# A change to a kernel

A Trainium2 kernel in raw Bass. Each change is traced through the code before it is run; then its result is given, and at the end why.

## The inputs

From the reference program:

~~~python
kernel_name = 'mk_prb_d2_jaxref_r8_49e8df'
~~~

The reference program's inputs, by name, type and shape:

~~~text
L0_attn_x: float32 [16, 256, 128]
L0_attn_Wqkv: float32 [384, 128]
L0_attn_Wout: float32 [128, 128]
L0_ffn_wg: float32 [128, 8]
L0_ffn_W: float32 [8, 128, 128]
L0_ffn_b: float32 [8, 128]
L1_attn_Wqkv: float32 [384, 128]
L1_attn_bqkv: float32 [384]
L1_attn_Wout: float32 [128, 128]
L1_attn_bout: float32 [128]
L1_attn_Wgate: float32 [128, 128]
L1_attn_bgate: float32 [128]
L1_attn_pos_bias: float32 [38, 16]
L1_ffn_gate_w: float32 [128, 8]
L1_ffn_gate_b: float32 [8]
L1_ffn_w1: float32 [8, 128, 512]
L1_ffn_b1: float32 [8, 512]
L1_ffn_w2: float32 [8, 512, 128]
L1_ffn_b2: float32 [8, 128]
L1_ffn_ws1: float32 [128, 512]
L1_ffn_bs1: float32 [512]
L1_ffn_ws2: float32 [512, 128]
L1_ffn_bs2: float32 [128]
~~~

## The kernel

This version passes the check below. Parts that the changes do not touch are left out, as marked.

~~~python
from contextlib import ExitStack
import concourse.bass as bass
from concourse import mybir
F32 = mybir.dt.float32
BF16 = mybir.dt.bfloat16
I32 = mybir.dt.int32
ALU = mybir.AluOpType
ACT = mybir.ActivationFunctionType
AX = mybir.AxisListType
P = 128
B, T, D = 16, 256, 128
H, DK = 16, 8
# ... lines 13 to 15 left out
SC = ST * P
# ... lines 17 to 20 left out
HROWS = 48
# ... lines 22 to 25 left out
BLK = 64
NB = T // BLK
PAIRS = H // 2
# ... lines 29 to 32 left out
PAIR_BLOCKS = ((0, 0), (1, T), (3, 2 * T - BLK))
RANK_BLOCKS = ((3, 0), (2, T), (0, 2 * T - BLK))
# ... lines 35 to 37 left out
LINE = T + BLK
HID = 512
HC = HID // P
SLOTS = 2 * P
BLOCKS = 2 * B * T // SLOTS + E
# ... lines 43 to 47 left out
def build(nc, x, wqkv0, wout0, wg0, w_exp0, b_exp0, wqkv1, bqkv1, wout1, bout1, wgate1, bgate1, pos_bias,
          gate_w, gate_b, w1, b1, w2, b2, ws1, bs1, ws2, bs2, out):
    scr_q = nc.dram_tensor("scr_q", (2, P, PAIRS * SC), BF16, kind="Internal").ap()
    scr_k = nc.dram_tensor("scr_k", (2, P, PAIRS * SC), BF16, kind="Internal").ap()
# ... lines 52 to 56 left out
    with ctx:
        def sb(name, shape, dt=F32):
            return ctx.enter_context(nc.sbuf_tensor(name, shape, dt))
        def sem(name):
            return ctx.enter_context(nc.semaphore(name))
# ... lines 62 to 66 left out
        two_ident = sb("two_ident", [P, BLK], BF16)
# ... lines 68 to 78 left out
        TW = PAIRS * T
        tables = sb("tables", [P, 4 * TW])
        key_table = tables[:, 0:TW].rearrange("p (a c) -> p a c", a=PAIRS)
        query_parts = tables[:, TW:2 * TW].bitcast(BF16).rearrange("p (h a c) -> p h a c", h=2, a=PAIRS)
        turned_key = tables[:, TW:2 * TW].rearrange("p (a c) -> p a c", a=PAIRS)
        turned_query = tables[:, 2 * TW:3 * TW].rearrange("p (a c) -> p a c", a=PAIRS)
# ... lines 85 to 89 left out
                block_bufs[name, u] = tables[:, at:at + width]
                at += width
        picked = tables[:, 0:2 * NT * D].rearrange("p (t k d) -> p t k d", k=2, d=D)
        ws1_sb = sb("ws1_sb", [P, HID])
        ws2_sb = sb("ws2_sb", [P, HC, D])
        pbT = sb("pbT", [H, len(OFFSETS)])
        lines = tables[0:H, 0:2 * LINE].rearrange("h (a c) -> h a c", a=2)
        slot0 = sb("slot0", [P, E])
        steps16 = sb("steps16", [P, B * T // SLOTS])
        numbers = sb("numbers", [P, BLOCKS])
        filled = sb("filled", [P, E])
        totals_last = sb("totals_last", [P, E])
        n_blocks = sb("n_blocks", [P, E])
        ends = [sb(f"ends{i}", [P, E]) for i in range(2)]
        block_e = sb("block_e", [P, BLOCKS])
        block_at = sb("block_at", [P, BLOCKS], I32)
        slots_at = sb("slots_at", [P, 2, NT], I32)
        slot0_of = sb("slot0_of", [P, E])
        token = sb("token", [P, NT])
        kept = sb("kept", [P, NT])
        gate0 = sb("gate0", [P, NT])
        slots0_at = sb("slots0_at", [P, NT], I32)
        slots0_from = sb("slots0_from", [P, NT], I32)
        xstat = sb("xstat", [P, SC])
        wraw = xstat[:].rearrange("p (c n) -> p c n", c=4)
        comb = sb("comb", [P, NT + ST, E])
        comb_s = sb("comb_s", [P, ST, E])
        combT = sb("combT", [4 * E + 2, P])
        acc = [sb(f"acc{i}", [P, ST, D]) for i in range(2)]
        spare = acc[0][:].rearrange("p t d -> p (t d)")
        passed = spare[:, 0:BLOCKS * E].rearrange("p (b e) -> p b e", e=E)
        many = spare[:, BLOCKS * E:BLOCKS * E + E * (B * T // SLOTS)].rearrange("p (e n) -> p e n", e=E)
        routes = sb("routes", [P, 3 * NT * E])
        rt = [routes[:, i * NT * E:(i + 1) * NT * E].rearrange("p (t e) -> p t e", e=E) for i in range(3)]
        rt += [xstat[:, i * NT * E:(i + 1) * NT * E].rearrange("p (t e) -> p t e", e=E) for i in range(2)]
        wraw1 = routes[:, 0:5 * P].rearrange("p (c n) -> p c n", c=5)
        rs = [sb(f"rs{i}", [P, NT]) for i in range(4)]
        eg = [sb(f"eg{u}", [P, SC]) for u in range(3)]
        brow = eg[0][0:E * HC + HC + 4, 0:P]
        unused = sb("unused", [P, 9])
        granules = sb("granules", [P, UNITS * 16])
        smax = sb("smax", [P, NB, PAIRS])
        mrest = sb("mrest", [P, NB, PAIRS])
        mparts = sb("mparts", [P, NB, 3, PAIRS], BF16)
        mT = sb("mT", [3 * PAIRS, 2, T], BF16)
        wT0 = sb("wT0", [P, 4, P])
        wv0 = sb("wv0", [P, P + E])
        stats = sb("stats", [P, NT, 6])
        moments = sb("moments", [P, NT, 2])
        var_eps = sb("var_eps", [P, NT])
        minus_half = sb("minus_half", [P, NT])
        rstd0 = sb("rstd0", [P, NT])
        newton = sb("newton", [P, NT])
        rstd = sb("rstd", [P, NT])
        shift = sb("shift", [P, NT])
        XNT = sb("XNT", [P, NS * SC])
        parts = {}
        for w in "qk":
            parts[w] = sb(f"{w}_parts", [P, 3, SC], BF16)
        rest = {w: sb(f"{w}_rest", [P, SC]) for w in "qk"}
        qs = [sb(f"qs{u}", [P, PAIRS, SC], BF16) for u in range(2)]
        ks = [sb(f"ks{u}", [P, PAIRS, SC], BF16) for u in range(2)]
        vals = [sb(f"vals{u}", [P, NB, PAIRS, VW]) for u in range(VB)]
        wide_all = sb("wide_all", [P, UNITS * 1024])
        wide = [wide_all[:, a:b] for a, b in ((0, HC * SLOTS), (HC * SLOTS, 2 * HC * SLOTS), (2 * HC * SLOTS, 2 * HC * SLOTS + HC * SC))]
        probs = [wide_all[:, i * 1024:(i + 1) * 1024] for i in range(UNITS)]
        heads_T = sb("heads_T", [P, 2, T // 32, 32])
        rden = sb("rden", [P, T // 32, 2, 2])
        divided = sb("divided", [P, T // 32, 2, 2, DK])
        ungated = heads_T[:, 0].rearrange("p q r -> p (q r)")
        heads = sb("heads", [P, T])
        psS = [ctx.enter_context(nc.psum_tensor(f"psS{i}", [P, 2, 512], F32)) for i in range(2)]
        psN = [ctx.enter_context(nc.psum_tensor(f"psN{i}", [P, 512], F32)) for i in range(2)]
        psA = ctx.enter_context(nc.psum_tensor("psA", [P, 512], F32))
        psB = ctx.enter_context(nc.psum_tensor("psB", [P, 512], F32))
        x_first, x_second, x_rest, x_last = sem("x_first"), sem("x_second"), sem("x_rest"), sem("x_last")
        w_in, wt_ps, wt_done, consts = sem("w_in"), sem("wt_ps"), sem("wt_done"), sem("consts")
        stat_done, mom_done, var_done, pow_done = sem("stat_done"), sem("mom_done"), sem("var_done"), sem("pow_done")
        newt, xn_done, xn_turned, xnT_done = sem("newt"), sem("xn_done"), sem("xn_turned"), sem("xnT_done")
        q_ps, k_ps, v_ps = sem("q_ps"), sem("k_ps"), sem("v_ps")
        hi_done, rest_done, mid_done, lo_done = sem("hi_done"), sem("rest_done"), sem("mid_done"), sem("lo_done")
        v_out, logits_out = sem("v_out"), sem("logits_out")
        scratch_in = sem("scratch_in")
        qk_in = [sem(f"qk_in{u}") for u in range(2)]
        scored, exp_done, clipped, weighed = sem("scored"), sem("exp_done"), sem("clipped"), sem("weighed")
        heads_turned, divided_done, ungated_done = sem("heads_turned"), sem("divided_done"), sem("ungated_done")
        rden_done, heads_done, out_ps, x_done = sem("rden_done"), sem("heads_done"), sem("out_ps"), sem("x_done")
        stored = [sem("stored0"), sem("stored1")]
        masks_done, ones_done = sem("masks_done"), sem("ones_done")
        late_in, later_in, wt1_ps, wt1_done = sem("late_in"), sem("later_in"), sem("wt1_ps"), sem("wt1_done")
        lines_done, lines_in = sem("lines_done"), sem("lines_in")
        key_table_in, query_table_in, pos_in = sem("key_table_in"), sem("query_table_in"), sem("pos_in")
        key_done, query_high, query_low = sem("key_done"), sem("query_high"), sem("query_low")
        cap_done, m_in = sem("cap_done"), sem("m_in")
        routing, loc_ps, route_exp, comb_done = sem("routing"), sem("loc_ps"), sem("route_exp"), sem("comb_done")
        counts_out = sem("counts_out")
        comb_s_done, combT_ps, combT_done = sem("comb_s_done"), sem("combT_ps"), sem("combT_done")
        bias_ps = sem("bias_ps")
        gate_ps, gate_read, eg_out = sem("gate_ps"), sem("gate_read"), sem("eg_out")
        ranked, maxed, neg_done, negT_ps, negT_done = sem("ranked"), sem("maxed"), sem("neg_done"), sem("negT_ps"), sem("negT_done")
        neg_step, lined, bias_added = sem("neg_step"), sem("lined"), sem("bias_added")
        combined, bias_step = sem("combined"), sem("bias_step")
        ONEHOT_AT, SHIFTED_AT, PLACED_AT, BOTH_AT, SECOND_AT, PLACED1_AT = 6, 7, 16, 38, 39, 46
        WT1 = 5
        LATE, LATER = 11, 16
        biased = sem("biased")
        slots_done, table_done = sem("slots_done"), sem("table_done")
        spare_in, slots_in = sem("spare_in"), sem("slots_in")
        x_in, w2_in, y_stored, picked_in = ([sem(f"{n}{u}") for u in range(2)] for n in ("x_in", "w2_in", "y_stored", "picked_in"))
        xb_turned, xb_done, b1_done, hidb_ps = sem("xb_turned"), sem("xb_done"), sem("b1_done"), sem("hidb_ps")
        gelub_done, yb_ps, yb_done, summed = sem("gelub_done"), sem("yb_ps"), sem("yb_done"), sem("summed")
        first_added = sem("first_added")
        slots0_done, slots0_in, b0_in = sem("slots0_done"), sem("slots0_in"), sem("b0_in")
        x0_in = [sem(f"x0_in{u}") for u in range(2)]
        y0_stored = [sem(f"y0_stored{u}") for u in range(2)]
        x0_turned, x0_done, y0_ps, y0_done = sem("x0_turned"), sem("x0_done"), sem("y0_ps"), sem("y0_done")
        logits_ps, normal_at = sem("logits_ps"), sem("normal_at")
        streamed = sem("streamed")
        yg_in = [sem(f"yg_in{u}") for u in range(2)]
        hid_ps, gelu_done, y_ps, y_used = sem("hid_ps"), sem("gelu_done"), sem("y_ps"), sem("y_used")
        block = ctx.enter_context(nc.Block())
        def steps(body, base=0):
            for s in range(base, base + NS):
                body(s, s == base, s == base + NS - 1)
        def weighed_by(n, i):
# ... lines 215 to 220 stand in the diff
            return XNT[:, step % NS * SC + start:step % NS * SC + start + width]
        def backward(t):
            return bass.AP(tensor=t.tensor, offset=t.offset + T - 1, ap=[t.ap[0], [T, PAIRS], [-1, T]])
        def group_of(step):
            if step >= NS:
                return len(GROUPS) + step - NS
            return [step in group for group in GROUPS].index(True)
        def group_tiles(step):
            steps_of = range(step - NS, step - NS + 1) if step >= NS else GROUPS[group_of(step)]
            return slice(steps_of[0] * ST, (steps_of[-1] + 1) * ST)
        def normal_tile(step, t):
            return XN[:, step % NS * ST + t, :]
        def spread_over(t, pattern):
            return bass.AP(tensor=t[:].tensor, offset=t[:].offset, ap=pattern)
        x0 = [acc[u][:].rearrange("p t d -> p (t d)") for u in range(2)]
        x0T = [eg[1 + u][:] for u in range(2)]
        y0 = [tables[:, 3 * TW + u * CAP:3 * TW + (u + 1) * CAP] for u in range(2)]
        x_tiles = x.rearrange("b (t p) d -> p (b t) d", p=P)
        @block.sync
        def _(sp):
            sp.dma_start(X[:, 0:ST, :], x_tiles[:, 0:ST, :]).then_inc(x_first, 16)
            sp.dma_start(pbT[:], pos_bias.rearrange("o h -> h o"), allow_slow_non_contiguous=True).then_inc(pos_in, 16)
            sp.dma_start(wraw[:, 0:3, :], wqkv0.rearrange("(c p) d -> p c d", p=P)).then_inc(w_in, 16)
            sp.dma_start(wraw[:, 3, :], wout0).then_inc(w_in, 16)
            sp.dma_start(wv0[:, P:P + E], wg0).then_inc(w_in, 16)
            sp.dma_start(X[:, ST:2 * ST, :], x_tiles[:, ST:2 * ST, :]).then_inc(x_second, 16)
            sp.dma_start(X[:, 2 * ST:4 * ST, :], x_tiles[:, 2 * ST:4 * ST, :]).then_inc(x_rest, 16)
            layer = [0]
            def late(dst, src):
                sp.dma_start(dst, src).then_inc(late_in, 16)
            def later(dst, src):
                sp.dma_start(dst, src).then_inc(later_in, 16)
            late(wraw1[:, 0:3, :], wqkv1.rearrange("(c p) d -> p c d", p=P))
            late(wraw1[:, 3, :], wout1)
            late(wraw1[:, 4, :], wgate1)
            for i in range(2):
                late(acc[i][:], w_exp0[4 * i:4 * i + 4].rearrange("e f h -> f e h"))
            late(brow[0:E * HC, :], b1.rearrange("e (c p) -> (e c) p", p=P))
            late(brow[E * HC:E * HC + HC, :], bs1.rearrange("(c p) -> c p", p=P))
            for c in range(2):
                sp.dma_start(brow[E * HC + HC + c:E * HC + HC + c + 1, :].rearrange("c (a d n) -> c a d n", a=2, d=DK),
                             bqkv1[c * P:(c + 1) * P].rearrange("(c n a d) -> c a d n", c=1, n=PAIRS, a=2),
                             allow_slow_non_contiguous=True).then_inc(late_in, 16)
            late(brow[E * HC + HC + 2:E * HC + HC + 3, :], bgate1.rearrange("(c p) -> c p", p=P))
            late(brow[E * HC + HC + 3:E * HC + HC + 4, :], bqkv1[2 * P:3 * P].rearrange("(c p) -> c p", p=P))
            x_rows = x.rearrange("b t d -> (b t) d")
            def fill_slots(first, rows):
                sp.dma_start(x_slots[first:first + rows, :].rearrange("(p a) d -> p (a d)", p=P),
                             x_rows[0:rows, :].rearrange("(p a) d -> p (a d)", p=P)).then_inc(spare_in, 16)
            fill_slots(0, B * T // 2)
            def spread(step):
                for n, i in ((0, 0), (1, 0), (0, 1), (0, 2), (1, 1), (1, 2)):
                    w, scr, done = "qk"[n], (scr_q, scr_k)[n], (hi_done, mid_done, lo_done)[i]
                    sp.wait_ge(done, 2 * step + n + 1)
                    first, copies, stride = PLACES[w][i]
                    for h2 in range(2):
                        sp.dma_start(bass.AP(tensor=scr.tensor,
                                             offset=scr.offset + (P * (step % 2) + BLK * h2 + DK * first) * PAIRS * SC,
                                             ap=[[SC, BLK], [DK * stride * PAIRS * SC, copies], [1, SC]]),
                                     bass.AP(tensor=parts[w][:].tensor,
                                             offset=parts[w][BLK * h2:BLK * (h2 + 1), i, :].offset,
                                             ap=[[3 * SC, BLK], [0, copies], [1, SC]])).then_inc(scratch_in, 16)
                sp.wait_ge(scratch_in, 192 * (step + 1))
            def load(step):
                if step >= 2:
# ... lines 286 to 291 stand in the diff
                        sp.dma_start(to[step % 2][rows].rearrange("r a t -> r (a t)"), scr[step % 2, rows, :]).then_inc(qk_in[step % 2], 16)
            def load_maxima(m):
                sp.wait_ge(negT_done, m + 1)
                n = m + B
                for h2 in range(2):
                    at = BLK * h2 + HROWS
                    sp.dma_start(qs[n // 2 % 2][at:at + 3, :, n % 2 * T:(n % 2 + 1) * T], mT[:, h2, :]).then_inc(m_in, 16)
            def load_table(to, a, heads_at, done):
                for u, h2 in enumerate(heads_at):
                    sp.dma_start(to[BLK * u:BLK * (u + 1)],
                                 bass.AP(tensor=scr_line.tensor, offset=scr_line.offset + (a * H + h2) * LINE,
                                         ap=[[1, BLK], [2 * LINE, PAIRS], [1, T]])).then_inc(done, 16)
            spread(0)
            load(0)
            sp.dma_start(X[:, 4 * ST:NT, :], x_tiles[:, 4 * ST:NT, :]).then_inc(x_last, 16)
            spread(1)
            load(1)
            sp.wait_ge(lines_done, 1)
            sp.dma_start(scr_line.rearrange("a h c -> h a c"), lines).then_inc(lines_in, 16)
            sp.dma_start(b0_all, b_exp0.rearrange("(a e) d -> a (e d)", a=1).to_broadcast([P, E * D])).then_inc(b0_in, 16)
            later(bias_g[:], gate_b.rearrange("(a n) -> a n", a=1).to_broadcast([P, E]))
            later(wv1[:, P:P + E], gate_w)
            later(ws1_sb[:], ws1)
            later(ws2_sb[:], ws2.rearrange("(c p) n -> p c n", p=P))
            for t in range(ST):
                later(bdiag1[E * t:E * (t + 1), t, :], b2)
                later(bdiag1[4 * E:4 * E + 1, t, :], bs2.rearrange("(a n) -> a n", a=1))
                later(bdiag1[4 * E + 1:4 * E + 2, t, :], bout1.rearrange("(a n) -> a n", a=1))
            def body(s, first, last):
                if s + 2 < NS:
                    spread(s + 2)
                if s + 2 < NS:
                    load(s + 2)
                if s == 0:
                    sp.wait_ge(lines_in, 16)
                    load_table(turned_key, 0, (0, 1), key_table_in)
                    load_table(turned_query, 1, (0, 0), query_table_in)
                    fill_slots(B * T // 2, B * T // 2)
                if s == 1:
                    sp.wait_ge(query_low, 1)
                    load_table(turned_query, 1, (1, 1), query_table_in)
            steps(body)
            layer[0] = 1
            spread(NS)
            load(NS)
            spread(NS + 1)
            load(NS + 1)
            load_maxima(0)
            def body1(s, first, last):
                n = 2 * s
                if s + 2 < 2 * NS:
                    spread(s + 2)
                load_maxima(n + 1 - B)
                if not last:
                    load_maxima(n + 2 - B)
                if s + 2 < 2 * NS:
                    load(s + 2)
                rows = (BLOCKS * SLOTS - B * T) // 2
                if s - NS < 2:
                    fill_slots(B * T + (s - NS) * rows, rows)
            steps(body1, NS)
            def load_block(j, u):
                e = sp.value_load(block_at[0:1, bass.ds(j, 1)], min_val=0, max_val=E - 1)
                if not (isinstance(j, int) and j < 2):
                    sp.wait_ge(hidb_ps, HC * (j - 1))
                sp.dma_start(block_bufs["x", u].rearrange("p (a d) -> p a d", a=2),
                             x_slots[bass.ds(j * SLOTS, SLOTS), :].rearrange("(a p) d -> p a d", p=P)).then_inc(x_in[u], 16)
                sp.dma_start(block_bufs["w1", u], w1[bass.ds(e, 1)].rearrange("a p n -> (a p) n")).then_inc(x_in[u], 16)
            def load_second(j, u):
                e = sp.value_load(block_at[0:1, bass.ds(j, 1)], min_val=0, max_val=E - 1)
                if not (isinstance(j, int) and j < 2):
                    sp.wait_ge(yb_ps, j - 1)
                sp.dma_start(block_bufs["w2", u].rearrange("p (c n) -> p c n", c=HC),
                             w2[bass.ds(e, 1)].rearrange("a (c p) n -> p (a c) n", p=P)).then_inc(w2_in[u], 16)
            def store_block(j, u):
                sp.wait_ge(yb_done, j + 1)
                sp.dma_start(y_slots[bass.ds(j * SLOTS, SLOTS), :].rearrange("(a p) d -> p a d", p=P),
                             block_bufs["y", u].rearrange("p (a d) -> p a d", a=2)).then_inc(y_stored[u], 16)
            sp.wait_ge(table_done, 1)
# ... lines 371 to 396 left out
        def _(pool):
# ... lines 398 to 426 left out
            def constant_rows(u):
                return pool.memset(ks[u][:].rearrange("p a t -> p (a t)").bitcast(F32), TWO_ONES)
# ... lines 429 to 444 left out
            def lower_query_table(h2):
                pool.wait_ge(query_high, h2 + 1)
                pool.wait_ge(lo_done, (8, 2 * NS)[h2])
                low_half = query_parts[BLK:P, h2]
                pool.tensor_tensor(low_half, backward(turned_query[BLK:P]), low_half, ALU.subtract).then_inc(query_low, 1)
# ... lines 450 to 479 left out
            def body(s, first, last):
# ... lines 481 to 483 left out
                elif s + 2 < NS and s not in (2, 3, 4):
# ... lines 485 to 549 left out
        def _(dve):
# ... lines 551 to 588 left out
            def clip(n, i):
                dve.wait_ge(exp_done, UNITS * n + i + 1)
                if i == 4:
                    to = probs[i].rearrange("p (a c) -> p a c", a=8)
                    top = bass.AP(tensor=cap[:].tensor, offset=cap[:].offset, ap=[[2 * T, P], [0, 8], [1, P]])
                else:
                    to = probs[i].rearrange("p (a c) -> p a c", a=2)
                    top = bass.AP(tensor=cap[:].tensor, offset=cap[:].offset, ap=[[2 * T, P], [0, 2], [1, 2 * T]])
                dve.scalar_tensor_tensor(out=to, in0=to, scalar=CLIP_LO, in1=top, op0=ALU.max, op1=ALU.min).then_inc(clipped, 1)
# ... lines 598 to 635 left out
            for u in range(VB):
                for h2 in range(2):
                    rows = slice(BLK * h2, BLK * (h2 + 1))
                    for h in range(2):
                        dve.memset(vals[u][rows, :, :, 2 * DK + h:2 * DK + h + 1], float(h == h2))
            dve.wait_ge(masks_done, 1)
            for h2 in range(2):
                rows = slice(BLK * h2, BLK * (h2 + 1))
                last = dve.tensor_copy(two_ident[rows, :], ident[rows, rows])
# ... lines 645 to 653 left out
            here, back = BLK - 1, T - 1
# ... lines 655 to 662 left out
            for h2 in range(2):
                rows = slice(BLK * h2, BLK * (h2 + 1))
                for _, at in PAIR_BLOCKS:
                    last = dve.tensor_copy(cap[rows, at:at + BLK], triangle[rows, rows])
# ... lines 667 to 811 left out
            def add_bias(n, i):
                dve.wait_ge(scored, UNITS * n + i + 1)
                dve.wait_ge(weighed, weighed_by(n - 1, i))
                if i == 4:
                    to = probs[i].rearrange("p (h g c) -> p h g c", h=2, g=4)
                    ps = psS[1][:].rearrange("p h (g c) -> p h g c", g=4)
                    table = key_table[:, :, 0:P].rearrange("p (g h) c -> p h g c", h=2)
                    last = [dve.tensor_tensor(to[:, h], ps[:, h], table[:, h], ALU.add) for h in range(2)][-1]
                else:
                    to = probs[i].rearrange("p (w c) -> p w c", w=2)
                    for b, at in PAIR_BLOCKS:
                        width = T - BLK * b
                        p0 = pair_of(i, 0)
                        last = dve.tensor_tensor(to[:, :, at:at + width], psS[1][:, :, at:at + width],
                                                 key_table[:, p0:p0 + 3:2, 0:width], ALU.add)
                last.then_inc(biased, 1)
            def maxima(m, i):
                for w in range(2):
                    unit = 2 * (UNITS * m + i) + w
                    dve.wait_ge(ranked, unit + 1)
                    dve.tensor_reduce(out=granules[:, 16 * i + 8 * w:16 * i + 8 * (w + 1)],
                                      in_=rank_bank(unit).rearrange("p (g c) -> p g c", c=BLK), axis=AX.X, op=ALU.max).then_inc(maxed, 1)
# ... lines 834 to 1022 left out
            def combine(s, pair, u):
# ... lines 1024 to 1026 left out
                for k in range(2):
                    for t in range(ST):
# ... lines 1029 to 1032 left out
                        done = dve.scalar_tensor_tensor(out=acc[u][:, t, :],
# ... lines 1034 to 1052 left out
        def _(act):
            act.wait_ge(wt_ps, 1)
            for c in range(2):
                act.activation(wT0[:, c, :].rearrange("p (a d n) -> p n a d", a=2, d=DK),
                               psA[:, c * P:(c + 1) * P].rearrange("p (n a d) -> p n a d", n=PAIRS, a=2), ACT.Copy)
# ... lines 1058 to 1060 left out
            act.activation(wv0[:, 0:P].rearrange("p (a n d) -> p a n d", a=2, n=PAIRS),
                           wT0[:, 2, :].rearrange("p (n a d) -> p a n d", a=2, n=PAIRS), ACT.Copy).then_inc(wt_done, 1)
# ... lines 1063 to 1072 left out
            def project(step, first):
                if not first:
                    act.wait_ge(scratch_in, 192 * step)
# ... lines 1076 to 1085 left out
            def values_out(step):
                for u, ps in enumerate((psB, psA) if layer[0] else (psA, psB)):
# ... lines 1088 to 1093 left out
                    for h2 in range(2):
                        rows = slice(BLK * h2, BLK * (h2 + 1))
                        at = vals[n % VB][rows, :, :, DK * h2:DK * (h2 + 1)]
                        last = act.activation(at, ps[rows, 0:T].rearrange("p (b a d) -> p b a d", b=NB, d=DK), ACT.Copy)
# ... lines 1098 to 1122 left out
            for c in range(2):
                act.activation(wT1[:, c, :].rearrange("p (a d n) -> p n a d", a=2, d=DK),
                               psA[:, c * P:(c + 1) * P].rearrange("p (n a d) -> p n a d", n=PAIRS, a=2), ACT.Copy,
# ... lines 1126 to 1128 left out
            act.activation(wv1[:, 0:P].rearrange("p (a n d) -> p a n d", a=2, n=PAIRS),
                           psA[:, 2 * P:3 * P].rearrange("p (n a d) -> p a n d", a=2, n=PAIRS), ACT.Copy).then_inc(wt1_done, 1)
# ... lines 1131 to 1215 left out
            def maxima_out(m):
# ... lines 1217 to 1220 left out
                act.activation(mT[:].rearrange("r h (b i) -> r h b i", b=NB),
                               ps[0:3 * PAIRS, :].rearrange("r (b h i) -> r h b i", b=NB, h=2), ACT.Copy).then_inc(negT_done, 1)
# ... lines 1223 to 1270 left out
                for c in range(HC):
                    act.wait_ge(hid_ps, HC * s + c + 1)
                    act.activation(wide[2][:, c * SC:(c + 1) * SC], psS[c // 2][:, c % 2, :], ACT.Gelu,
                                   bias=bcol[:, E * HC + c:E * HC + c + 1]).then_inc(gelu_done, 1)
                    if c == 1:
                        combT_out(s)
            def blocks(j, u):
                act.wait_ge(b1_done, j + 1)
                if not (isinstance(j, int) and j < 2):
                    act.wait_ge(yb_ps, j - 1)
                for c in range(HC):
                    act.wait_ge(hidb_ps, HC * j + 2 * (c // 2) + 2)
                    act.activation(wide[u][:, c * SLOTS:(c + 1) * SLOTS], psS[u][:, c // 2, c % 2 * SLOTS:(c % 2 + 1) * SLOTS],
                                   ACT.Gelu, bias=block_bufs["b1", u][:, c:c + 1]).then_inc(gelub_done, 1)
            shared(0)
            for j in range(2):
                blocks(j, j)
            with act.Fori(1, BLOCKS // 2) as i:
                for u in range(2):
                    blocks(2 * i + u, u)
            with act.Fori(FRONT, NS) as s:
                shared(s)
        @block.tensor
        def _(pe):
            pe.wait_ge(masks_done, 1)
            pe.wait_ge(w_in, 48)
            for c in range(4):
                last = pe.transpose(psA[:, c * P:(c + 1) * P], wraw[:, c, :], ident[:])
            last.then_inc(wt_ps, 1)
            def turn(step):
                pe.wait_ge(xn_done, step + 1)
                for t in range(ST):
                    last = pe.transpose(psA[:, t * P:(t + 1) * P], normal_tile(step, t), ident[:])
                last.then_inc(xn_turned, 1)
            def project(step):
                pe.wait_ge(xnT_done, step + 1)
                w = wT1 if layer[0] else wT0
                pe.matmul(psA[:], w[:, 0, :], normal_T(step), start=True, stop=True).then_inc(q_ps, 1)
                pe.matmul(psB[:], w[:, 1, :], normal_T(step), start=True, stop=True).then_inc(k_ps, 1)
            def value_product(step, u, ps, wv):
                for b in range(NB):
                    for h2 in range(2):
                        at = u * T + b * BLK
                        last = pe.matmul(ps[BLK * h2:BLK * (h2 + 1), b * BLK:(b + 1) * BLK], normal_T(step, at, BLK),
                                         wv[:, h2 * BLK:(h2 + 1) * BLK], start=(b == 0), stop=True, skip_group_check=True)
                last.then_inc(v_ps, 1)
            def logits(wv):
                for r, ps in enumerate((psA, psB)):
                    for g in range(4):
                        at = r * NT // 2 * P + 32 * g
                        last = pe.matmul(ps[32 * g:32 * g + E, :], wv[:, P:P + E],
                                         bass.AP(tensor=XNT[:].tensor, offset=XNT[:, at:at + 1].offset,
                                                 ap=[[NS * SC, P], [P, NT // 2], [1, 32]]), start=True, stop=True, skip_group_check=True)
                last.then_inc(logits_ps, 1)
            def values(step):
                for u, ps in ((0, psA), (1, psB)):
                    pe.wait_ge(rest_done, 2 * min(step + (step > 0), NS - 1) + u + 1)
                    if u and step > 1:
                        pe.wait_ge(x_done, 2 * step - 2)
                    value_product(step, u, ps, wv0)
            def values_read(n):
                pe.wait_ge(v_out, n)
            def score_unit(n, i, ps, rows, done):
                qb, kb, t0 = qs[n // 2 % 2], ks[n // 2 % 2], n % 2 * T
                cells = []
                if i < 4:
                    for b, at in PAIR_BLOCKS:
                        cells += [(w, pair_of(i, w), b, at) for w in range(2)]
                else:
                    cells += [(p % 2, p, 2, p // 2 * P) for p in range(PAIRS)]
                begun = set()
                for w, p, b, at in cells:
                    width = T - BLK * b
                    for h2 in range(2):
                        r = BLK * h2
                        last = pe.matmul(ps[r:r + BLK, w, at:at + width], kb[r:r + rows, p, t0 + BLK * b:t0 + BLK * (b + 1)],
                                         qb[r:r + rows, p, t0 + BLK * b:t0 + T], start=(w not in begun), stop=True, skip_group_check=True)
                    begun.add(w)
                if done is not None:
                    last.then_inc(done, 1)
# ... lines 1351 to 1357 stand in the diff
            def weigh(n, k):
                u = 0 if layer[0] else n % 2
                if layer[0]:
                    pe.wait_ge(exp_done, UNITS * n + (2, 4, 5)[k])
                else:
                    pe.wait_ge(clipped, UNITS * n + (2, 4, 5)[k])
                if k == 0:
                    pe.wait_ge(v_out, n + 1)
                    if layer[0]:
                        pe.wait_ge(heads_turned, n)
                    elif n >= 2:
                        pe.wait_ge(heads_turned, n - 1)
                if k < 2:
                    cells = [(b, at, k, [(k + 2 * g, 2 * k + g // 2, g % 2) for g in range(4)]) for b, at in PAIR_BLOCKS]
                else:
                    cells = [(2, None, j, [(2 * g + j, 4, j) for g in range(4)]) for j in range(2)]
                for b, at, a, group in cells:
                    width = T - BLK * b
                    to = a * T + BLK * b
                    for g, (p, i, w) in enumerate(group):
                        from_ = w * 2 * T + (p // 2 * P if at is None else at)
                        last = pe.matmul(psN[u][VW * g:VW * (g + 1), to:to + width], vals[n % VB][:, b, p, :],
                                         probs[i][:, from_:from_ + width], start=(k == 0 and b == 0), stop=(k == 2),
                                         skip_group_check=True)
                last.then_inc(weighed, 1)
            def out_project(u, n):
                pe.wait_ge(heads_done, n + 1)
                ps = psB if u else psA
                for t in range(2):
                    last = pe.matmul(ps[:, t * D:(t + 1) * D], heads[:, t * P:(t + 1) * P], (wT1 if layer[0] else wT0)[:, 3, :],
                                     start=True, stop=True)
                last.then_inc(out_ps, 1)
            layer = [0]
            pe.wait_ge(wt_done, 2)
            turn(0)
            project(0)
            values(0)
            values_read(1)
            turn(1)
            values_read(2)
            pe.wait_ge(late_in, 16 * LATE)
            pe.wait_ge(xnT_done, 2)
            for e in range(4):
                last = pe.transpose(psA[:, e * P:(e + 1) * P], acc[0][:, e, :], ident[:])
            last.then_inc(wt1_ps, 1)
            for e in range(4):
                last = pe.transpose(psB[:, e * P:(e + 1) * P], acc[1][:, e, :], ident[:])
            last.then_inc(wt1_ps, 1)
            pe.wait_ge(wt1_done, 1)
            for c in range(4):
                last = pe.transpose(psA[:, c * P:(c + 1) * P], wraw1[:, c, :], ident[:])
            last.then_inc(wt1_ps, 1)
            pe.wait_ge(wt1_done, 2)
            pe.transpose(psB[:, 0:P], wraw1[:, 4, :], ident[:])
            nb = E * HC + HC + 4
            pe.transpose(psB[:, P:P + nb], brow, ident[0:nb, 0:nb]).then_inc(wt1_ps, 1)
            pe.wait_ge(wt1_done, WT1)
            project(1)
            pe.wait_ge(rest_done, 3)
            turn(2)
            pe.wait_ge(ones_done, 1)
            pe.wait_ge(masks_done, 3)
            def count_tokens(chosen):
                flat = chosen.rearrange("p t e -> p (t e)")
                pe.matmul(psB[:, 0:NT * E], upper[:], flat, start=True, stop=True)
                pe.matmul(psB[:, NT * E:2 * NT * E], ones_sq[:], flat, start=True, stop=True).then_inc(loc_ps, 1)
            def turn_expert(e):
                ps = psA if e % 4 < 2 else psB
                pe.wait_ge(x0_in[e % 2], 16 * (e // 2 + 1))
                for t in range(ST):
                    last = pe.transpose(ps[:, t * P:(t + 1) * P], x0[e % 2][:, t * D:(t + 1) * D], ident[:])
                last.then_inc(x0_turned, 1)
            def expert(e):
                ps = psN[e % 4 < 2]
                pe.wait_ge(x0_done, e + 1)
                for t in range(ST):
                    last = pe.matmul(ps[:, t * D:(t + 1) * D], x0T[e % 2][:, t * P:(t + 1) * P], w0T[:, e, :],
                                     start=True, stop=True)
# ... lines 1436 to 1462 left out
                if s == 1:
                    pe.wait_ge(xnT_done, 6)
                    turn(6)
                if experts:
                    turn_expert(e)
                score(n, 3)
                if s == 1:
                    pe.wait_ge(xnT_done, 7)
                    turn(7)
                if e > 0:
                    pe.wait_ge(y0_done, e)
                weigh(n, 0)
                if s + 2 < NS:
                    if s == 0:
                        pe.wait_ge(xnT_done, 4)
                    if s == 1:
                        pe.wait_ge(xnT_done, 8)
                    if s == 2:
                        pe.wait_ge(counts_out, 1)
                    if experts:
                        pe.wait_ge(x0_done, e + 1)
                    project(s + 2)
                score(n, 4)
                if n:
                    pe.wait_ge(rest_done, 2 * min(s + 2, NS - 1) + 2)
                    out_project(1, n - 1)
                if experts:
                    pe.wait_ge(heads_done, n)
                    expert(e)
                    pe.wait_ge(rest_done, 2 * min(s + 2, NS - 1) + 1)
                    turn_expert(e + 1)
                score(n + 1, 0)
                weigh(n, 1)
                score(n + 1, 1)
                if experts:
                    pe.wait_ge(y0_done, e + 1)
                    expert(e + 1)
                weigh(n, 2)
                score(n + 1, 2)
                if not last:
                    if experts:
                        pe.wait_ge(x0_done, e + 2)
                    values(s + 1)
                score(n + 1, 3)
                if experts:
                    pe.wait_ge(y0_done, e + 2)
                weigh(n + 1, 0)
                if not last:
                    values_read(n + 4)
                if s == 0:
                    turn(4)
                if s == 1:
                    logits(wv0)
                if experts:
                    pe.wait_ge(x_done, n)
                    turn_expert(e + 2)
                score(n + 1, 4)
                if s == 0:
                    pe.wait_ge(xnT_done, 5)
                if s == 1:
                    pe.wait_ge(logits_out, 1)
                out_project(0, n)
                if experts:
                    pe.wait_ge(heads_done, n + 1)
                    expert(e + 2)
                    turn_expert(e + 3)
            steps(body)
            weigh(B - 1, 1)
            weigh(B - 1, 2)
            layer[0] = 1
            def score1(n, i):
                c = UNITS * n + i
                if i == 0:
                    pe.wait_ge(m_in, 32 * (n - B + 1))
                if c == UNITS * B:
                    pe.wait_ge(exp_done, c)
                else:
                    pe.wait_ge(biased, c - UNITS * B)
                score_unit(n, i, psS[1], HROWS + 3, scored)
# ... lines 1542 to 1548 stand in the diff
                qb, kb, t0 = qs[n // 2 % 2], ks[n // 2 % 2], n % 2 * T
                for w in range(2):
                    unit = 2 * (UNITS * m + i) + w
                    bank = rank_bank(unit)
                    if unit >= 3:
                        pe.wait_ge(maxed, unit - 2)
                    if unit == 2:
                        pe.wait_ge(heads_turned, B)
                    if i < 4:
                        cells = [(pair_of(i, w), b, at) for b, at in RANK_BLOCKS]
                    else:
                        cells = [(p, 1, p // 2 * P) for p in range(w, PAIRS, 2)]
                    for c, (p, b, at) in enumerate(cells):
                        width = BLK * (b + 1)
                        for h2 in range(2):
                            r = BLK * h2
                            pe.matmul(bank[r:r + BLK, at:at + width], qb[r:r + HROWS, p, t0 + BLK * b:t0 + BLK * (b + 1)],
                                      kb[r:r + HROWS, p, t0:t0 + width], start=(c == 0), stop=True, skip_group_check=True)
                    if i < 4:
                        for p, b, at in cells:
                            width = BLK * (b + 1)
                            for h2 in range(2):
                                last = pe.matmul(bank[BLK * h2:BLK * (h2 + 1), at:at + width], two_ident[:],
                                                 query_parts[:, h2, p, T - width:T], start=False, stop=True, skip_group_check=True)
                    else:
                        for h2 in range(2):
                            last = pe.matmul(bank[BLK * h2:BLK * (h2 + 1), :], two_ident[:],
                                             query_parts[:, h2, w:PAIRS:2, P:T], start=False, stop=True, skip_group_check=True)
                    last.then_inc(ranked, 1)
            def turn_maxima(m):
                pe.wait_ge(neg_done, m + 1)
                n = m + B
                if m:
                    pe.wait_ge(negT_done, m)
                ps = psB if m % 2 == 0 else psA
                values_read(min(n + 2 + n % 2, TOTAL))
                pe.wait_ge(x_done, n - 2)
                for b in range(NB):
                    last = pe.matmul(ps[0:3 * PAIRS, b * P:(b + 1) * P], mparts[:, b].rearrange("p k a -> p (k a)"), ident16[:],
                                     start=True, stop=True)
                last.then_inc(negT_ps, 1)
            def turn_weights(n):
                pe.wait_ge(comb_s_done, n + 1)
                pe.transpose(psA[0:4 * E, 0:P], comb_s[:].rearrange("p t e -> p (t e)"), ident[:]).then_inc(combT_ps, 1)
            def bias_product(n):
                pe.wait_ge(combT_done, n + 1)
                pe.matmul(psA[:], combT[:], bdiag1[:].rearrange("k t d -> k (t d)"), start=True, stop=True).then_inc(bias_ps, 1)
            def gate(step):
                pe.matmul(psA[:], wT1[:, 4, :], normal_T(step), start=True, stop=True).then_inc(gate_ps, 1)
            def values1(step):
                for u, ps in ((0, psB), (1, psA)):
                    if u == 0:
                        pe.wait_ge(rest_done, 2 * min(step + (step > NS), 2 * NS - 1) + 2)
                    else:
                        pe.wait_ge(rest_done, 2 * min(step + (step > NS), 2 * NS - 1) + 1)
                    value_product(step, u, ps, wv1)
            pe.wait_ge(wt1_done, WT1)
            pe.wait_ge(later_in, 16 * LATER)
            pe.wait_ge(x_done, B - 1)
            turn(NS)
            pe.wait_ge(xnT_done, NS + 1)
            gate(NS)
            pe.wait_ge(gate_read, 1)
            project(NS)
            layer[0] = 0
            pe.wait_ge(rest_done, 2 * NS + 2)
            out_project(1, B - 1)
            layer[0] = 1
            pe.wait_ge(x_done, B)
            values1(NS)
            values_read(B + 2)
            turn(NS + 1)
            project(NS + 1)
            pe.wait_ge(rest_done, 2 * NS + 4)
            for i in range(UNITS):
                rank(0, i)
            turn_maxima(0)
            def body1(s, first, last):
                n = 2 * s
# ... lines 1628 to 1788 left out
~~~

## The check

Each version is built for the chip and then run in the instruction-level simulator with its race detector on. The run must end, and the outputs must be finite and agree with the reference within bounds. A version can fail by a data race, a semaphore race, a deadlock, NaN or inf, wrong values, a read of memory that it has not written, or a refusal by the build. The simulator fills memory that was never written with NaN and refuses most reads of bytes that still belong to an earlier tile. The race detector takes semaphore waits and drains, with what follows from them, as order. Queue order serves between TensorE's matmuls and transposes, except in the row-tile case below; on another engine it does not order a compute instruction's write after an earlier compute instruction's read, whatever the distance. It also counts as data races, when nothing orders them, two engines on one PSUM bank and 32-partition quadrant, reads included; two matmuls from different row tiles of one tiling mode into one bank and quadrant; and two Pool instructions in which different Q7 cores both read or both write the same 16 partitions, the cores being counted from each operand's start partition. A wait on an engine's compute instruction covers its earlier compute instructions. Most reads of SBUF or PSUM bytes last written under another tensor's name are refused, padding included.

## Change 1, to the kernel above

~~~diff
--- before.py
+++ after.py
@@ -215,6 +215,9 @@
             return 3 * n + (1, 1, 2, 2, 3)[i]
         def rank_bank(unit):
             return psN[1] if unit % 3 == 2 else psS[0][:, unit % 3]
+        def loaded_by(n):
+            halves = 1 if n // 2 % 2 == 0 and n else 0
+            return 64 * (n // 4 + 1 + halves)
         def pair_of(i, w):
             return i // 2 + 4 * (i % 2) + 2 * w
         def normal_T(step, start=0, width=SC):
@@ -286,6 +289,15 @@
                     sp.wait_ge(scored, 2 * UNITS * (step - 1))
                 else:
                     sp.wait_ge(consts, 5)
+                if step == 0:
+                    for u in range(2):
+                        cols = slice(u * T, (u + 1) * T)
+                        for scr, to in ((scr_q, qs), (scr_k, ks)):
+                            for h2 in range(2):
+                                rows = slice(BLK * h2, BLK * h2 + HROWS)
+                                sp.dma_start(to[0][rows, :, cols], scr[0, rows, :].rearrange("r (a t) -> r a t", a=PAIRS)[:, :, cols])\
+                                    .then_inc(qk_in[0], 16)
+                    return
                 for scr, to in ((scr_q, qs), (scr_k, ks)):
                     for h2 in range(2):
                         rows = slice(BLK * h2, BLK * h2 + HROWS)
@@ -1351,7 +1363,7 @@
             def score(n, i):
                 c = UNITS * n + i
                 if i == 0:
-                    pe.wait_ge(qk_in[n // 2 % 2], 64 * (n // 4 + 1))
+                    pe.wait_ge(qk_in[n // 2 % 2], loaded_by(n))
                 if c >= 2:
                     pe.wait_ge(exp_done, c - 1)
                 score_unit(n, i, psS[c % 2], HROWS, scored)
@@ -1542,7 +1554,7 @@
             def rank(m, i):
                 n = m + B
                 if i == 0:
-                    pe.wait_ge(qk_in[n // 2 % 2], 64 * (n // 4 + 1))
+                    pe.wait_ge(qk_in[n // 2 % 2], loaded_by(n))
                 if m == 0 and i == 0:
                     pe.wait_ge(exp_done, UNITS * B)
                     pe.wait_ge(query_low, 2)
~~~

### Trace

1. The diff, hunk by hunk.
 - Hunk 1 adds `loaded_by(n)`, which returns `64 * (n // 4 + 1 + halves)`, with `halves` 1 when `n // 2` is even and `n` is nonzero.
 - Hunk 2 gives `load(0)` its own branch: eight DMAs in place of four, split by column half `u`, all `.then_inc(qk_in[0], 16)`, then `return`.
 - Hunk 3 makes `score(n, i)` wait for `loaded_by(n)` on `qk_in[n // 2 % 2]`.
 - Hunk 4 does the same in `rank(m, i)` with `n = m + B`.
 The buffers touched are `qs[0]` and `ks[0]`; the semaphore touched is `qk_in[0]`.

2. Shapes of the new DMAs. `SC = ST * P` and `TW = PAIRS * T`. A step carries two batch rows (`t0 = n % 2 * T`), so SC is 512 with T 256. The destination `to[0][rows, :, cols]` is 48 partitions by 8 pairs by 256 bf16. The source `scr[0, rows, :]` is viewed as `r a t` with a = 8 and t = 512, then cut to the same 256 columns. Both are [48, 8, 256], their last dim is contiguous (512 bytes), and partitions come from dim 0 alone. The dtype is BF16 on both sides, so no cast is asked of the SP queue. Row ranges are 0:48 and 64:112, as before. The operands are legal.

3. Coverage. Do the eight pieces write what the four wrote? The halves are columns 0:256 and 256:512 of every pair, for q and k and both `h2`. Their union is the old area, and no byte is written twice. The scratch source is complete, since `spread(0)` ends with `sp.wait_ge(scratch_in, 192 * (step + 1))`, which is 12 DMAs of 16. The `return` comes after the `consts` wait in the else arm, so the constant rows keep the order they had.

4. Totals on the semaphores. `qk_in[0]` gets 128 from load(0), then 64 from each of steps 2, 4, 6 and so on. `qk_in[1]` gets 64 from each odd step.
 - n = 0: wait 64 of 128.
 - n = 1: 64 * (0 + 1 + 1) = 128, the full load.
 - n = 2, 3: `n // 2` is 1, so 64 on `qk_in[1]`, the full load(1).
 - n = 4: 64 * (1 + 1 + 1) = 192 = 128 + 64, full.
 - n = 6: 64 * (1 + 1) = 128 on `qk_in[1]`, steps 1 and 3, full.
 - n = 16 (first `rank`): 64 * (4 + 1 + 1) = 384; steps 0, 2, 4, 6, 8 give 128 + 4 * 64 = 384.
 - n = 31: 64 * (7 + 1) = 512 on `qk_in[1]`, eight odd steps of 64.
 No value exceeds what is incremented, so these waits cannot starve.

5. Can load(2) add to `qk_in[0]` before the 128 wait has been met? It first waits `scored >= 2 * UNITS * (step - 1)`, which is all ten units of n = 0 and n = 1. The five of n = 1 come after `score(1, 0)` has passed its wait for 128. So every increment of 64 at step 2 lies after the earlier waits. That place is closed by the `scored` wait.

6. The n = 0 wait. `score(0, 0)` runs `pe.wait_ge(qk_in[0], 64)`. SP issues the `u = 0` group (q h2=0, q h2=1, k h2=0, k h2=1) and then the `u = 1` group, with no wait between the groups. All eight share one semaphore and can be in flight together. Is the count 64 necessarily made by the first four?

7. The Trainium skill, in "DMA: Bandwidth & Descriptors", says that a DMA's 16 increments come from up to 16 engines that finish independently, that completion is not FIFO per issuing engine, and that with two DMAs in flight on one semaphore a lower count can be reached by the later one's increments. Here each transfer has 48 partitions as its slowest dim, so it spreads over 16 engines. A fast engine may have posted its +1 for all eight transfers while a slow one has posted none. Eight engines with eight increments each already make 64, while the other eight engines have landed nothing. So 64 does not stand for "four first transfers landed".

8. Does another line order it? Between issue and `score(0, 0)`, PE waits on `v_out`, `xn_done`, `late_in`, `xnT_done`, `wt1_done`, `rest_done`, `ones_done` and `masks_done` in the printed lines. None of these is signalled by the SP queue after load(0)'s transfers complete. `late_in` belongs to DMAs issued earlier, and SP makes no wait on `qk_in` in printed code. Lines 1436 to 1462, holding the first part of the body, are left out, but the diff leaves them untouched. Nothing printed separates the two groups.

9. Consequence at the reader. `score_unit(0, ...)` takes `t0 = 0` and reads columns 0:256 of `ks[0]` and `qs[0]` on 48 rows. With the wait met early, some of those rows may still be unwritten. The disputed bytes are the first half's, so a data race stands behind the wait as well; its root is that increments from `u = 1` can meet a wait meant for `u = 0`. Before the change the wait of 64 needed all four DMAs' full increments, so no choice of increments existed.

10. How do neighbouring partial waits look? `x_first`, `x_second`, `x_rest` and `x_last` are separate semaphores for one tensor, `w_in` is waited at 48 after exactly three DMAs, `late_in` at 16 * 11 after eleven, and `query_table_in` has its second pair of DMAs held behind `query_low`. In these the count waited for is the whole of what can be outstanding. The new 64 of 128 is the exception.

11. Remaining places. SP's later work is held by its usual waits, and space is unchanged since no buffer is added. `rank` uses full totals by step 4. No operand is refused and no cycle appears.

12. Weighing. The only fault is the n = 0 wait for 64 while 128 increments are in flight from unordered DMAs on one semaphore. It depends on structure rather than on a lucky schedule, so a detector that follows increments should meet it at the first score. The matching data race on `qs[0]` and `ks[0]` is the second way of naming it. Wrong values are unlikely to be seen first if transfers land roughly in order. The forecast is a semaphore race on `qk_in[0]`.

Verdict before the run: it fails with a semaphore race (chance of passing: 9 in 100).

### Result

The version failed with a semaphore race.

~~~text
SemaphoreRace: PE (I-5404) waits for semaphore $126 qk_in0 >= 64, which can be met by SP (I-91) (incremented it to 16), SP (I-92) (incremented it to 32), SP (I-93) (incremented it to 48), SP (I-94) (incremented it to 64) and also by SP (I-95) (incremented it to 80), SP (I-96) (incremented it to 96), SP (I-97) (incremented it to 112), SP (I-98) (incremented it to 128): on hardware the wait may pass after either.
~~~

## Trying a fix

Steps 6, 7 and 9 found this: PE I-5404 is `score(0, 0)`'s wait for `qk_in0 >= 64`; I-91 to I-94 are load(0)'s `u = 0` DMAs and I-95 to I-98 its `u = 1` DMAs. The second group needs its own semaphore.

~~~diff
--- before.py
+++ after.py
@@ -172,4 +172,5 @@
         scratch_in = sem("scratch_in")
         qk_in = [sem(f"qk_in{u}") for u in range(2)]
+        half_in = sem("half_in")
         scored, exp_done, clipped, weighed = sem("scored"), sem("exp_done"), sem("clipped"), sem("weighed")
         heads_turned, divided_done, ungated_done = sem("heads_turned"), sem("divided_done"), sem("ungated_done")
@@ -217,6 +218,5 @@
             return psN[1] if unit % 3 == 2 else psS[0][:, unit % 3]
         def loaded_by(n):
-            halves = 1 if n // 2 % 2 == 0 and n else 0
-            return 64 * (n // 4 + 1 + halves)
+            return 64 * (n // 4 + 1)
         def pair_of(i, w):
             return i // 2 + 4 * (i % 2) + 2 * w
@@ -297,5 +297,5 @@
                                 rows = slice(BLK * h2, BLK * h2 + HROWS)
                                 sp.dma_start(to[0][rows, :, cols], scr[0, rows, :].rearrange("r (a t) -> r a t", a=PAIRS)[:, :, cols])\
-                                    .then_inc(qk_in[0], 16)
+                                    .then_inc((qk_in[0], half_in)[u], 16)
                     return
                 for scr, to in ((scr_q, qs), (scr_k, ks)):
@@ -331,4 +331,6 @@
                 later(bdiag1[4 * E + 1:4 * E + 2, t, :], bout1.rearrange("(a n) -> a n", a=1))
             def body(s, first, last):
+                if s == 0:
+                    sp.wait_ge(half_in, 64)
                 if s + 2 < NS:
                     spread(s + 2)
@@ -1367,4 +1369,6 @@
                 if c >= 2:
                     pe.wait_ge(exp_done, c - 1)
+                if c == UNITS:
+                    pe.wait_ge(half_in, 64)
                 score_unit(n, i, psS[c % 2], HROWS, scored)
             def weigh(n, k):
~~~

Each half's four DMAs alone make 64. `score(1, 0)` waits for `half_in`, and load(2) follows both waits through `scored`. A hidden hazard is also closed: `project(2)` precedes `score(1, 0)`, so `spread(2)` could overwrite scratch that the `u = 1` DMAs still read; SP now waits first. Neither wait can starve, because the eight DMAs need no later signal. The risks are one more semaphore and a dependence in left-out lines on the old full wait. Chance of passing: 88 in 100.

The patched version passed the check.

The run confirms that no wait is left which two groups of DMAs can meet; the patched version was not run on a chip. It cures the fault, and `score(0, 0)` still starts on the first half alone. The hidden hazard named above does not exist in the printed lines: between load(0) and `spread(2)`, SP runs `spread(1)`, whose DMAs have 64 as their slowest dim and so run on the same 16 rings as load(0)'s, and it waits for their full count. In one ring a later packet's write comes after an earlier packet's read, so load(0)'s reads of the scratch are over before `spread(2)`. SP's wait on `half_in` is therefore not part of the cure.

## Why change 1 failed

The deciding rule stands in the message and on the Trainium skill's DMA page: completion is not FIFO per issuing engine, and two DMAs in flight on one semaphore can fill each other's count. Before the change four DMAs made the whole 64 of step 0, so the wait had no choice of increments, and `load(2)` could add more only after `scored`. By the skill's rule a chip running the failing version could read stale `qs[0]` and `ks[0]` (not run).

The trace in hindsight. The forecast of the trace was right. Step 7 decided it, after step 6 had put the right question. The message settles the doubt left by lines 1436 to 1462, on which step 8 partly rested: no line there orders the groups. The totals in step 4 recount correctly for the failing version, 384 at n = 16 and 512 at n = 31; in the patched version `qk_in[0]` gets 64 from step 0, so n = 16 waits for 320. The data race of step 9 was not reported. Step 11 does not treat the source side: the old full wait in `score(0, 0)` also stood before `project(2)`, and so before `spread(2)` rewrites `scr_q[0]` and `scr_k[0]`. Its loss there does no harm, since the wait in `spread(1)` already orders load(0)'s reads before that rewrite.

To carry over. When a load is split so that a consumer can start on its first part, check that the parts in flight together do not share a semaphore with a wait below their common total; issue order on the SP queue does not say which DMA supplied the count. Check too what else the old full wait protected, such as the reuse of the load's source.
